# A change to a kernel

A Trainium2 kernel in raw Bass. Each change is traced through the code before it is run; then its result is given, and at the end why.

## The inputs

From the reference program:

~~~python
kernel_name = 'mk_xattn_ffn_d4_seqx_r4_7f59fb'
~~~

The reference program's inputs, by name, type and shape:

~~~text
x: float32 [4, 512, 512]
ctx_1024: float32 [4, 512, 256]
fside_BxSx2_0: float32 [4, 512, 2]
L0_xattn_in_proj_w: float32 [512, 256]
L0_xattn_conv_w: float32 [512, 4]
L0_xattn_conv_b: float32 [512]
L0_xattn_x_proj_w: float32 [48, 512]
L0_xattn_dt_proj_w: float32 [512, 16]
L0_xattn_dt_proj_b: float32 [512]
L0_xattn_A_log: float32 [512, 16]
L0_xattn_D: float32 [512]
L0_ffn_gate_W_packed: int32 [4096, 256]
L0_ffn_gate_scales: float32 [4096, 16]
L0_ffn_up_W_packed: int32 [4096, 256]
L0_ffn_up_scales: float32 [4096, 16]
L0_ffn_down_W_packed: int32 [512, 2048]
L0_ffn_down_scales: float32 [512, 128]
L1_xattn_Wq: float32 [512, 512]
L1_xattn_Wkv: float32 [256, 1024]
L1_xattn_Wout: float32 [512, 512]
L1_xattn_bout: float32 [512]
L1_ffn_w_gate: float32 [2048, 512]
L1_ffn_w_up: float32 [2048, 512]
L1_ffn_w_down: float32 [512, 2048]
L2_xattn_Wq: float32 [128, 256]
L2_xattn_bq: float32 [128]
L2_xattn_Wk: float32 [128, 256]
L2_xattn_bk: float32 [128]
L2_ffn_w1: float32 [2048, 512]
L2_ffn_g1: float32 [512]
L2_ffn_w2: float32 [2048, 512]
L2_ffn_g2: float32 [512]
L2_ffn_w3: float32 [512, 2048]
L2_ffn_g3: float32 [2048]
L3_xattn_in_proj_w: float32 [512, 256]
L3_xattn_conv_w: float32 [512, 1, 4]
L3_xattn_conv_b: float32 [512]
L3_xattn_x_proj_w: float32 [48, 512]
L3_xattn_dt_proj_w: float32 [512, 16]
L3_xattn_dt_proj_b: float32 [512]
L3_xattn_A_log: float32 [512, 16]
L3_xattn_D: float32 [512]
L3_ffn_W_gate: float32 [16, 512]
L3_ffn_W_qkv: float32 [1536, 512]
~~~

## The kernel

This version passes the check below. Parts that the changes do not touch are left out, as marked.

~~~python
from contextlib import ExitStack
import numpy as np
import concourse.bass as bass
from concourse import mybir
F32 = mybir.dt.float32
BF16 = mybir.dt.bfloat16
F16 = mybir.dt.float16
F32R = mybir.dt.float32r
I32 = mybir.dt.int32
ALU = mybir.AluOpType
ACT = mybir.ActivationFunctionType
AX = mybir.AxisListType
P = 128
B, L, D = 4, 512, 512
# ... lines 15 to 17 left out
KD = D // P
# ... lines 19 to 23 left out
        self.eng, self.sem, self.n, self.base = eng, sem, 0, 0
# ... lines 25 to 35 left out
        self.nc, self.ctx, self.count = nc, ctx, 0
# ... lines 37 to 39 left out
        self.ident = self.sb("ident", [P, P])
# ... lines 41 to 48 left out
    def sem(self, name):
        return self.nc.alloc_semaphore(name)
# ... lines 51 to 56 left out
        self.EB, self.R, self.N, self.TAPS = in_w.shape[0] // P, dt_w.shape[1], a_log.shape[1], conv_w.shape[1]
# ... lines 58 to 82 left out
def stage_start(chip, x, ctx_dram, weights):
    nc = chip.nc
    X, ctxT, ident = chip.X, chip.ctxT, chip.ident
    with ExitStack() as st:
        cn = chip.sb("ctx_rows", [P, NT, C], F32, st)
        pt = chip.ps("ctx_pt", [P, 2, 4, P], F32, st)
        s_c = chip.sem("start_ctx")
# ... lines 90 to 93 left out
        def _(sp):
            sp.dma_start(cn[:], ctx_dram.rearrange("b (t p) c -> p (b t) c", p=P)).then_inc(s_c, 16)
# ... lines 96 to 99 left out
        def _(pool):
            pool.memset(ident[:], 0.0).then_inc(s_one, 1)
# ... lines 102 to 105 left out
        def _(pe):
            pe.wait_ge(s_id, 1)
            pe.wait_ge(s_c, 16)
# ... lines 109 to 125 left out
        def _(dve):
            dve.wait_ge(s_id, 1)
            dve.tensor_copy(chip.identb[:], ident[:]).then_inc(s_idb, 1)
# ... lines 129 to 181 left out
def stage_mamba(chip, name, bc_dram, weights, then=None, given=None):
    nc, X, XN, ctxT, ident = chip.nc, chip.X, chip.XN, chip.ctxT, chip.ident
    EB, R, N, TAPS, W = weights.EB, weights.R, weights.N, weights.TAPS, weights.W
    EH = EB // 2
    FIRST, NB = 1 if given else 0, B + 1 if then else B
    NU = 2 * N
    with ExitStack() as st:
        def sb(n, shape, dt=F32):
            return chip.sb(f"{name}_{n}", shape, dt, st)
        def sem(n):
            return chip.sem(f"{name}_{n}")
        in_T, x_T, dt_T = sb("in_T", [P, KC, EB * P]), sb("x_T", [P, EB, W]), sb("dt_T", [R, EB * P])
        a_in, a_neg = weights.a_in, sb("a_neg", [P, EB, N])
        parked, bc_parked = then[1:] if then else given if given else (None, None)
# ... lines 196 to 200 left out
        xdbl, positive = sb("xdbl", [W, L]), XN[:, 3 * TB:4 * TB, :]
        u, delta, du = ([sb(f"{n}{i}", [P, EB, L]) for i in range(2)] for n in ("u", "delta", "du"))
        NH, NA, ND = 4, 3, 4
        dB = [sb(f"dB{i}", [P, EH, L])[:] for i in range(2)]
# ... lines 205 to 211 left out
        ps_y, ps_w = chip.ps(name + "_y", [P, EH, L], F32, st), chip.ps(name + "_w", [P, 2, L], F32, st)
# ... lines 213 to 216 left out
        def owned(n):
            return sum(own(i) for i in range(n))
# ... lines 219 to 221 left out
        s_wg, s_wgc, s_diag, s_park = sem("reweigh"), sem("reweigh_copied"), sem("diagonals"), sem("parked")
        s_given, s_gu = [sem(f"given{h}") for h in range(2)], sem("given_u")
        s_a, s_skip, s_pad = sem("a"), sem("skip"), sem("padded")
        s_x, s_xin, s_conv, s_u = sem("x_proj_in"), sem("xin"), sem("conv"), sem("u")
# ... lines 226 to 232 stand in the diff
        s_ad, s_ap = sem("added_first"), sem("added_second")
        s_z, s_y0, s_yt, s_add = sem("gate"), sem("y_start"), sem("y_transposed"), sem("added")
        s_yz = [sem("gated_first"), sem("gated_second")]
# ... lines 236 to 242 stand in the diff
        REWEIGH_LAG = 1 if given else 3
        DIAGONALS = {(0, 3 + e): e for e in range(EB)} if given else {(2, 20 + e): e for e in range(EB)} if then else {}
        def project_at(b):
            return (3, 4, 5, 6) if b < FIRST else PROJECT
# ... lines 247 to 253 stand in the diff
            for k in range(NU):
                here = []
                if b and k in TURN:
                    here.append(("turn", b - 1, TURN.index(k)))
                here += [("reweigh", b, i) for i in REWEIGH.get((b, k), ())]
                if b + 1 < NB:
                    if k in project_at(b):
                        here.append(("project", b + 1, project_at(b).index(k)))
                    if k in CONV:
                        here.append(("conv", b + 1, CONV.index(k)))
                    if k == XDBL:
# ... lines 265 to 270 stand in the diff
        PLACE = {item: n for n, item in enumerate(ITEMS)}
        def bank(*item):
            return ps_w[:, PLACE[item] % 2, :]
        @block.sync
        def _(sp):
            def park_or_load(i, h):
                part = parked[i][:, h * EH:(h + 1) * EH, :]
                here = (u, delta, du)[i][0][:, h * EH:(h + 1) * EH, :]
                if given:
                    sp.dma_start(here, part).then_inc(s_given[h] if i else s_gu, 16)
                else:
                    sp.dma_start(part, here).then_inc(s_park, 16)
# ... lines 283 to 290 left out
            if given:
# ... lines 292 to 301 left out
                    park_or_load(i, 1)
            for b in range(NB):
                if b >= FIRST:
                    sp.wait_ge(s_dblc, b + 1)
# ... lines 306 to 312 stand in the diff
                    sp.wait_ge(s_park, 96)
                    break
                if then and b == 1:
                    sp.wait_ge(s_wt, 1)
# ... lines 317 to 320 left out
        def first_weights(pe):
            pe.wait_ge(weights.s_rows, weights.ROWS)
            for k in range(KC):
                for e in range(EB):
                    m = pe.transpose(ps_w[:, k, e * P:(e + 1) * P], in_rows[:, e, k * P:(k + 1) * P], ident[:])
            for e in range(EB):
                m = pe.transpose(ps_y[:, 0, e * W:(e + 1) * W], x_rows[:, e * P:(e + 1) * P], ident[0:W, 0:W])
                m = pe.transpose(ps_y[0:R, 1, e * P:(e + 1) * P], dt_rows[:, e, :], ident[:])
            m.then_inc(s_wt, 1)
            pe.wait_ge(s_wc, 3)
            pe.wait_ge(s_skip, EB)
            pe.wait_ge(s_diag, EB * TAPS)
            pe.wait_ge(s_pad, 2)
# ... lines 334 to 340 stand in the diff
            def free_bank(n):
                if n < 2:
                    return
                kind, b, i = ITEMS[n - 2]
                if kind == "reweigh":
                    pe.wait_ge(s_wgc, i + 1)
                elif kind == "project":
                    pe.wait_ge(s_xin, b * EB + i + 1)
                elif kind == "conv":
                    pe.wait_ge(s_u, b * EB + i + 1)
                elif kind == "xdbl":
# ... lines 352 to 357 stand in the diff
                out = bank(kind, b, i)
                free_bank(PLACE[kind, b, i])
                if kind == "reweigh":
                    pe.wait_ge(nxt.s_rows, nxt.ROWS)
                    for e in range(EB):
                        cols = slice(e * P, (e + 1) * P)
                        if i < KC:
                            m = pe.transpose(out[:, cols], in_rows[:, e, i * P:(i + 1) * P], ident[:])
                        elif i == KC:
                            m = pe.transpose(out[:, e * W:(e + 1) * W], x_rows[:, cols], ident[0:W, 0:W])
                        else:
                            m = pe.transpose(out[0:R, cols], dt_rows[:, e, :], ident[:])
                    m.then_inc(s_wg, 1)
                elif kind == "project":
                    if i == 0 and b >= (FIRST if given else B):
# ... lines 373 to 376 left out
                    m.then_inc(s_x, 1)
                elif kind == "conv":
                    pe.wait_ge(s_xin, b * EB + i + 1)
                    if given:
                        pe.wait_ge(s_pad, 2)
                        pe.wait_ge(s_diag, EB * TAPS)
                    elif b == B:
# ... lines 384 to 386 left out
                    m.then_inc(s_conv, 1)
                elif kind == "xdbl":
                    pe.wait_ge(s_u, (b + 1) * EB)
                    for e in range(EB):
                        m = pe.matmul(out[0:W], x_T[:, e, :], u[b % 2][:, e, :], start=(e == 0), stop=(e == EB - 1))
                    m.then_inc(s_dbl, 1)
# ... lines 393 to 398 stand in the diff
                    for e in range(EB):
                        m = pe.transpose(out[:, e * P:(e + 1) * P], gate(b)[:, e, i * P:(i + 1) * P], ident[:])
                    m.then_inc(s_yt, 1)
            def y_start(b, h, j):
                if 2 * b + h:
                    pe.wait_ge(s_yz[j], 2 * b + h)
                elif given:
# ... lines 406 to 408 left out
                pe.matmul(ps_y[:, j, :], skip[:, h * EH + j, :], u[b % 2][:, h * EH + j, :],
                          start=True, stop=True).then_inc(s_y0, 1)
            def add_dve(n):
                pe.wait_ge(s_hd, n + 1)
                pe.matmul(ps_y[:, 0, :], ident[:], HD[n % NH], start=False, stop=True,
                          skip_group_check=True).then_inc(s_ad, 1)
            def add_pool(n):
# ... lines 416 to 419 left out
                pe.matmul(ps_y[:, 1, :], ident[:], HP[n % NH], start=False, stop=True,
                          skip_group_check=True).then_inc(s_ap, 1)
            for item in ITEMS[:BEFORE]:
# ... lines 423 to 440 left out
            for item in ITEMS[-TB:]:
                work(*item)
        @block.scalar
        def _(act):
# ... lines 445 to 451 stand in the diff
                act.copy(in_T[:], ps_w[:, 0:KC, :]).then_inc(s_wc, 1)
                act.copy(x_T[:], ps_y[:, 0, 0:EB * W].rearrange("p (e w) -> p e w", e=EB)).then_inc(s_wc, 1)
                act.copy(dt_T[:], ps_y[0:R, 1, :]).then_inc(s_wc, 1)
            act.wait_ge(s_pad, 2)
            def reweigh(b, i):
                act.wait_ge(s_wg, i + 1)
                out = bank("reweigh", b, i)
                if i < KC:
                    act.copy(in_T[:, i, :], out).then_inc(s_wgc, 1)
                elif i == KC:
                    act.copy(x_T[:], out[:, 0:EB * W].rearrange("p (e w) -> p e w", e=EB)).then_inc(s_wgc, 1)
                else:
                    act.copy(dt_T[:], out[0:R]).then_inc(s_wgc, 1)
            def copy_in(b, e):
                act.wait_ge(s_x, b * EB + e + 1)
                if b:
                    act.wait_ge(s_err, b)
                    act.wait_ge(s_conv, b * EB)
                act.copy(xin[:, e, TAPS - 1:], bank("project", b, e)).then_inc(s_xin, 1)
            def silu(b, e):
                act.wait_ge(s_conv, b * EB + e + 1)
# ... lines 473 to 479 stand in the diff
            def gates(b):
                act.wait_ge(norm.s_sh, 1)
                if b >= 2:
                    act.wait_ge(s_yt, TB * (b - 1))
# ... lines 484 to 487 left out
            def copy_xdbl(b):
                act.wait_ge(s_dbl, b + 1)
                if b > FIRST:
                    act.wait_ge(s_bcd, 16 * (b - FIRST))
                    act.wait_ge(s_dt, b * EB)
                act.copy(xdbl[:], bank("xdbl", b, 0)[0:W]).then_inc(s_dblc, 1)
# ... lines 494 to 500 stand in the diff
                               bias=small(b)[:, e, TAPS + 1:TAPS + 2]).then_inc(s_relu, 1)
            def exp_part(b):
                act.wait_ge(s_ab, (b + 1) * EB)
                act.wait_ge(s_conv, (b + 1) * EB)
                act.activation(xin[:, :, TAPS - 1:], delta[b % 2][:], ACT.Exp, scale=-1.0).then_inc(s_e, 1)
# ... lines 506 to 511 stand in the diff
                for e in range(EB):
                    silu(0, e)
                copy_xdbl(0)
                for e in range(EB):
                    step(0, e)
# ... lines 517 to 524 stand in the diff
                    if b < FIRST and k % N == 0:
                        act.wait_ge(s_given[k // N], 32)
                    if k == SILU[0]:
                        gates(b)
                    for i in REWEIGH.get((b, k - REWEIGH_LAG), ()):
                        reweigh(b, i)
                    if b + 1 < NB:
                        if k - LAG in project_at(b):
                            copy_in(b + 1, project_at(b).index(k - LAG))
                        if k in SILU:
                            for e in range(2):
                                silu(b + 1, 2 * SILU.index(k) + e)
                        if k - LAG == XDBL:
                            copy_xdbl(b + 1)
                        if k - LAG in STEP:
                            step(b + 1, STEP.index(k - LAG))
                        if k == EXP:
# ... lines 542 to 547 stand in the diff
                            act.wait_ge(s_sc, i - NA + 1)
                        act.activation(dA[:, i % NA, :], delta[b % 2][:, e, :], ACT.Exp,
# ... lines 550 to 575 stand in the diff
                    if n >= ND:
                        pool.wait_ge(s_sc, 2 * (n - ND + 1))
                    pool.tensor_tensor(dB[n % ND][:], du[b % 2][:, h * EH:(h + 1) * EH, :],
                                       BC[n % NS][:, 0:1, :].broadcast_to([P, EH, L]), ALU.mult).then_inc(s_dB, 1)
# ... lines 580 to 584 left out
        def _(dve):
            ch = Chain(dve, s_c)
# ... lines 587 to 589 left out
            def diagonals(e, values):
                for k in range(TAPS):
                    dve.tensor_scalar(taps[:, e, k, :], ident[:], values[:, e, k:k + 1], None, ALU.mult).then_inc(s_diag, 1)
            dve.wait_ge(weights.s_small, weights.SMALL)
            for e in range(EB):
                dve.tensor_scalar(skip[:, e, :], ident[:], weights.small[:, e, TAPS + 2:TAPS + 3], None,
                                  ALU.mult).then_inc(s_skip, 1)
# ... lines 597 to 604 stand in the diff
                ex, t = xin[:, :, TAPS - 1:], du[b % 2]
# ... lines 606 to 618 stand in the diff
                dve.wait_ge(s_z, EB * (b + 1))
                at = gate(b)[:, h * EH + j, :]
                dve.tensor_tensor(at, at, ps_y[:, j, :], ALU.mult).then_inc(s_yz[j], 1)
            def add_y(b, t):
                dve.wait_ge(s_yt, b * TB + t + 1)
                at = X[:, b * TB + t, :]
                dve.tensor_tensor(at, at, bank("turn", b, t), ALU.add).then_inc(s_add, 1)
            def first_scan(n):
# ... lines 627 to 631 left out
                dve.tensor_tensor_scan(ps_H[:], dA[:, 2 * n % NA, :], dB[n % ND][:, 0, :], 0.0,
                                       ALU.mult, ALU.add).then_inc(s_sc, 1)
            def second_scan(n, out):
# ... lines 635 to 637 left out
                elif n >= NH:
                    dve.wait_ge(s_ap, n - NH + 1)
                dve.tensor_tensor_scan(out, dA[:, (2 * n + 1) % NA, :], dB[n % ND][:, 1, :], 0.0,
                                       ALU.mult, ALU.add).then_inc(s_sc, 1)
# ... lines 642 to 648 left out
                dve.wait_ge(s_sc, 2 * n + 2)
                if n >= NH:
                    dve.wait_ge(s_ap, n - NH + 1)
                dve.tensor_tensor(HP[n % NH], ps_H[:], BC[n % NS][:, 1, :], ALU.mult).then_inc(s_ho, 1)
# ... lines 653 to 659 stand in the diff
                        norm.inverse(dve)
                    if (b, k) in DIAGONALS:
                        if then:
                            dve.wait_ge(nxt.s_small, nxt.SMALL)
                            dve.wait_ge(s_conv, B * EB)
                        diagonals(DIAGONALS[b, k], nxt.small)
                    if k % N in GATED and b * 2 + k // N:
                        gated(b * 2 + k // N - 1, GATED.index(k % N))
                    if b and k - 2 in TURN:
                        add_y(b - 1, TURN.index(k - 2))
# ... lines 670 to 677 stand in the diff
                        first_product(n)
                        second_scan(n, ps_H[:])
                        second_product(n)
                    else:
                        second_scan(n, HP[n % NH])
                        first_product(n)
            for j in range(EH):
# ... lines 685 to 687 left out
def transpose_norm(chip, name, xnT, preload=lambda sp: None):
    XN, ident = chip.XN, chip.ident
    with ExitStack() as st:
# ... lines 691 to 698 left out
        def _(pe):
            for t in range(NT):
                if t >= 8:
                    pe.wait_ge((s_a, s_d)[t % 2], (t - 8) // 2 + 1)
                for k in range(width):
                    m = pe.transpose(pt[:, t % 8, k * P:(k + 1) * P], XN[:, t, k * P:(k + 1) * P], ident[:])
                m.then_inc(s_t, 1)
        @block.scalar
        def _(act):
            for t in range(0, NT, 2):
                act.wait_ge(s_t, t + 1)
                act.copy(xnT[:, :, t * P:(t + 1) * P],
# ... lines 711 to 719 left out
def split_norm_transposed(chip, name, high, low, preload):
    XN, ident = chip.XN, chip.ident
    with ExitStack() as st:
# ... lines 723 to 728 left out
        def bank(t):
            return pt[:, t % 8, :].rearrange("p (k t) -> p k t", k=KD)
# ... lines 731 to 734 left out
        def _(pe):
            for t in range(NT):
# ... lines 737 to 739 left out
                for k in range(KD):
                    m = pe.transpose(pt[:, t % 8, k * P:(k + 1) * P], XN[:, t, k * P:(k + 1) * P], ident[:])
                m.then_inc(s_t, 1)
        @block.scalar
        def _(act):
            norm.root(act)
            norm.odd_rows(act)
            for t in range(NT):
                act.wait_ge(s_t, t + 1)
                act.activation(at(high, t), bank(t), ACT.Copy, scale=X_UP).then_inc(s_h, 1)
# ... lines 750 to 758 left out
def stage_ffn4(chip, name, parked, ternary, gate_w, gate_s, up_w, up_s, down_w, down_s):
    nc, X, XN, ctxT, ident = chip.nc, chip.X, chip.XN, chip.ctxT, chip.ident
    F = gate_w.shape[0]
    G = F // 512
# ... lines 763 to 767 left out
    with ExitStack() as st:
        def sb(n, shape, dt=F32):
            return chip.sb(f"{name}_{n}", shape, dt, st)
        def sem(n):
            return chip.sem(f"{name}_{n}")
# ... lines 773 to 777 left out
        def load(sp, g, first=False):
# ... lines 779 to 810 left out
        s_g, s_u, s_gel, s_int, s_dn = sem("gate"), sem("up"), sem("gelu"), sem("inter"), sem("down")
# ... lines 812 to 822 left out
        TURN_INTO = {(g, q): (g * 14 - 14 + 2 * (q - 9), 2) for g in range(1, G - 1) for q in range(9, SLOTS)}
# ... lines 824 to 828 left out
        def _(sp):
# ... lines 830 to 845 left out
            for g in range(G):
                for q in range(SLOTS):
# ... lines 848 to 852 left out
                    z, count = TURN_INTO.get((g, q), (0, 0))
# ... lines 854 to 863 left out
        def dve_decode(dve, g, step, parked_wait=False):
# ... lines 865 to 878 left out
            elif op == 2:
                dve.wait_ge(s_code, 2 * unit + 2)
                dve.tensor_scalar(sgn[i], sign[i], -0.25, 1.0, ALU.mult, ALU.add).then_inc(s_sgn, 1)
            elif op == 3:
                dve.tensor_scalar(mag[i][:], code, 2.0, -8.0, ALU.mult, ALU.add).then_inc(s_mag, 1)
            elif op == 4:
                dve.wait_ge(s_mag, 3 * unit + 1)
                dve.scalar_tensor_tensor(out=mag[i][:], in0=code, scalar=-2.0, in1=mag[i][:],
                                         op0=ALU.add, op1=ALU.max).then_inc(s_mag, 1)
# ... lines 888 to 891 left out
        def normed_scales(dve, g, gb, m):
# ... lines 893 to 900 left out
            dve.tensor_scalar(inv[:], power[:].bitcast(I32), -1.0, float((254 + W_UP) << 23), ALU.mult,
                              ALU.add).then_inc(s_pow, 1)
# ... lines 903 to 926 left out
        def _(pe):
            pe.sem_inc(s_dn, 2)
# ... lines 929 to 952 left out
            def group(g, gb, prepare, first=False):
                for q in range(SLOTS):
# ... lines 955 to 977 left out
                    product(ps_u[:], gb, 1, cols, toks).then_inc(s_u, 1)
# ... lines 979 to 991 left out
        def _(act):
            act.sem_inc(s_gel, 1)
            act.sem_inc(s_wt, 2)
            def group(g, gb, prepare, first=False):
                for q in range(SLOTS):
# ... lines 997 to 1012 left out
                    act.copy(ih[q % 2][:], inter).then_inc(s_ih, 1)
# ... lines 1014 to 1027 left out
        def _(pool):
            pool.sem_inc(s_V, 2)
# ... lines 1030 to 1053 left out
        def _(dve):
            dve.sem_inc(s_int, 1)
            dve.sem_inc(s_fold, 1)
            dve.sem_inc(s_lo, 2)
            dve.memset(ones[:], 1.0).then_inc(s_one, 1)
            def fold(g, tc):
# ... lines 1060 to 1063 left out
                dve.tensor_tensor(x, x, ps_acc[:], ALU.add).then_inc(s_fold, 1)
            def thresholds(j):
# ... lines 1066 to 1070 left out
                dve.tensor_scalar(th[:, j, 0:1], mean, small, factor, ALU.add, ALU.mult).then_inc(s_thr, 1)
# ... lines 1072 to 1087 left out
            def group(g, gb, prepare, first=False):
                for q in range(SLOTS):
                    n = g * SLOTS + q
                    dve.wait_ge(s_u, n + 1)
# ... lines 1092 to 1108 left out
                    if 1 <= g <= NT3 and q == 1:
                        dve.wait_ge(s_abs, PIECES * g)
                        dve.tensor_reduce(psum1[:, g - 1:g], part[:, g - 1, :], AX.X, ALU.add).then_inc(s_p1, 1)
                    if 1 <= g <= NT3 and q == 3:
                        thresholds(g - 1)
                    z, count = TURN_INTO.get((g, q), (0, 0))
# ... lines 1115 to 1136 left out
def stage_mix(chip, name, wq, bq, wk, bk):
    nc, X, XN, ctxT, ident = chip.nc, chip.X, chip.XN, chip.ctxT, chip.ident
    DH = wq.shape[0]
    with ExitStack() as st:
        def sb(n, shape, dt=F32):
            return chip.sb(f"{name}_{n}", shape, dt, st)
        def sem(n):
            return chip.sem(f"{name}_{n}")
# ... lines 1145 to 1154 left out
        s_qk, s_qc, s_e, s_top, s_exp, s_inv, s_att = (sem(n) for n in (
# ... lines 1156 to 1170 left out
        def _(pe):
            pe.sem_inc(s_t, 1)
# ... lines 1173 to 1185 left out
            with pe.Fori(0, B) as b:
# ... lines 1187 to 1193 left out
                for r in range(TB):
                    pe.matmul(ps_e[:, r, :], qkT[:, 0, r * P:(r + 1) * P], qkT[:, 1, :],
                              start=True, stop=True).then_inc(s_e, 1)
# ... lines 1197 to 1210 left out
        def _(act):
            act.sem_inc(s_tc, 2)
            act.wait_ge(s_w, 1)
            act.copy(wT[:].rearrange("p i k d -> p (i k d)"), ps_t[:, 0, 0:4 * DH]).then_inc(s_wc, 1)
# ... lines 1215 to 1230 left out
        def _(dve):
            dve.sem_inc(s_f, 2)
# ... lines 1233 to 1235 left out
            with dve.Fori(0, B) as b:
                for r in range(TB):
                    dve.wait_ge(s_e, b * TB + r + 1)
# ... lines 1239 to 1244 left out
                for l in range(TB):
                    dve.wait_ge(s_o, b * TB + l + 1)
                    x = X[:, bass.ds(b * TB + l, 1), :].rearrange("p o d -> p (o d)")
                    dve.tensor_tensor(x, x, ps_o[:, l % 2, :], ALU.add).then_inc(s_f, 1)
# ... lines 1249 to 1272 left out
    def load(self, sp, u, part=None):
# ... lines 1274 to 1285 left out
def attention_core(chip, name, hs, first, add, spare, out=None, parked=None, restore=None):
    nc, X, XN, ident, identb = chip.nc, chip.X, chip.XN, chip.ident, chip.identb
# ... lines 1288 to 1290 left out
    G = P // VP
    HH = H // 2
    NB = 3
    UB = U // B
    dst = X if add else XN
    with ExitStack() as st:
        def sb(n, shape, dt=F32):
            return chip.sb(f"{name}_{n}", shape, dt, st)
        def sem(n):
            return chip.sem(f"{name}_{n}")
# ... lines 1301 to 1310 left out
        NR = 3
# ... lines 1312 to 1315 left out
        def ps_m(n):
            bank = ps_a[0:2 * HH, (TB * HH * (n + 1) + (2 * G if n + 1 < 2 * U else 0)) % NR, 0:TB * P // 2]
# ... lines 1318 to 1348 left out
        def _(sp):
            def load(u):
                if u >= NB:
                    sp.wait_ge(s_pv, 2 * UG * (u - NB + 1) + 2)
                buffers[u % NB].load(sp, u)
            def max_rows(u, hh):
# ... lines 1355 to 1358 left out
                sp.dma_start(qS[u % NB][0][ROWS:R0, hh * HH:(hh + 1) * HH, :], hs.m[u, hh]).then_inc(s_ml, 16)
# ... lines 1360 to 1373 left out
        def _(pool):
# ... lines 1375 to 1385 left out
            pool.wait_ge(s_one, 2 * NB)
# ... lines 1387 to 1400 left out
        def _(pe):
# ... lines 1402 to 1410 left out
            def A(u, g, half, e, j):
# ... lines 1412 to 1415 left out
                if half == 0 and e == 0:
                    pe.wait_ge(s_in[i], 16 * NIN * (u // NB + 1))
# ... lines 1418 to 1490 left out
            pe.sem_inc(s_pv, 2)
            pe.sem_inc(s_yt, 1)
            if hs.causal:
                pe.wait_ge(s_mask, 2)
            for u in range(-1, U):
                if u == 0:
                    pe.wait_ge(s_one, 2 * NB)
# ... lines 1498 to 1510 left out
        def _(act):
# ... lines 1512 to 1517 left out
            def copy_group(g):
                act.wait_ge(s_pv, 2 * (g + 1) + 2)
                act.wait_ge(s_yt, g + 1)
                act.copy(yT[:], ps_v[:]).then_inc(s_yc, 1)
# ... lines 1522 to 1527 left out
            def copy_max(n):
# ... lines 1529 to 1531 left out
                act.copy(mrow[n % 2][:], ps_m(n).rearrange("p q t -> p (q t)")).then_inc(s_mc, 1)
            act.sem_inc(s_exp, NR)
# ... lines 1534 to 1547 left out
        def _(dve):
            dve.sem_inc(s_red, NR)
            dve.sem_inc(s_norm, 1)
# ... lines 1551 to 1559 left out
            def norm(u, ug):
# ... lines 1561 to 1563 left out
                dve.wait_ge(s_inv, (2 if add else 1) * g + 1)
# ... lines 1565 to 1567 left out
                if add:
                    dve.tensor_tensor(y[:], heads_y[:, :, :, 0:hd], f, ALU.mult).then_inc(s_inv, 1)
                    dve.wait_ge(s_inv, 2 * g + 2)
                    dve.tensor_tensor(out, out, y[:], ALU.add).then_inc(s_norm, 1)
# ... lines 1572 to 1597 left out
def rope_tables(chip, name, pos, freq, cosT, sinT, preload):
    nc, ident = chip.nc, chip.ident
# ... lines 1600 to 1602 left out
    with ExitStack() as st:
        def sb(n, shape, dt=F32):
            return chip.sb(f"{name}_{n}", shape, dt, st)
        def sem(n):
            return chip.sem(f"{name}_{n}")
# ... lines 1608 to 1612 left out
        s_ld, s_t, s_pc, s_a, s_ac, s_c, s_r = (sem(n) for n in ("ld", "t", "pos", "angle", "ac", "chain", "reduced"))
# ... lines 1614 to 1631 left out
        def _(act):
            act.wait_ge(s_t, 1)
            act.copy(posT[:], ps[0:A]).then_inc(s_pc, 1)
# ... lines 1635 to 1657 left out
def stage_attention(chip, name, hs, pos, freq, wq, wkv, wout, bout):
    nc, X, XN, ctxT, ident = chip.nc, chip.X, chip.XN, chip.ctxT, chip.ident
# ... lines 1660 to 1669 left out
    with ExitStack() as st:
        def sb(n, shape, dt=F32, c=st):
            return chip.sb(f"{name}_{n}", shape, dt, c)
        def sem(n):
            return chip.sem(f"{name}_{n}")
# ... lines 1675 to 1698 left out
        ITEMS = [(w, b, g) for b in range(B) for g in range(KD) for w in "qk"]
        block = st.enter_context(nc.Block())
        @block.sync
        def _(sp):
# ... lines 1703 to 1721 left out
            for i in range(2):
                sp.wait_ge(s_st[i], 16 * len(ITEMS) // 2)
# ... lines 1724 to 1774 left out
        def _(pool):
            for i in range(2):
                pool.memset(vrow[i][:, :, hs.hd:V], 1.0).then_inc(s_one, 1)
            for n in range(len(ITEMS)):
# ... lines 1779 to 1781 left out
                pool.tensor_tensor(rb[i][:], ra[i][:], rb[i][:], ALU.add).then_inc(s_ro, 1)
# ... lines 1783 to 1785 left out
        def _(act):
            act.wait_ge(s_one, 2)
            def copy_raw(n):
# ... lines 1789 to 1792 left out
                act.copy(raw[n % 2][:], ps[:, n % 2, :]).then_inc(s_raw, 1)
            copy_raw(0)
            for n in range(len(ITEMS)):
# ... lines 1796 to 1801 left out
                act.copy(parts[i][:, 0, :], rb[i][:]).then_inc(s_p1, 1)
                act.wait_ge(s_r1, n + 1)
                act.copy(parts[i][:, 1, :], ra[i][:]).then_inc(s_p2, 1)
# ... lines 1805 to 1814 left out
def out_projection(chip, name, wout, bout, s_back):
    nc, X = chip.nc, chip.X
    with ExitStack() as st:
# ... lines 1818 to 1838 left out
        def _(pool):
            pool.wait_ge(s_w, 32)
            pool.wait_ge(s_back, 16 * B)
            for t in range(NT):
                pool.tensor_tensor(X[:, t, :], X[:, t, :], bias[:], ALU.add).then_inc(s_b, 1)
        @block.vector
        def _(dve):
            for t in range(NT):
                dve.wait_ge(s_b, t + 1)
                dve.wait_ge(s_o, t + 1)
                dve.tensor_tensor(X[:, t, :], X[:, t, :], ps[:, t % 4, :], ALU.add).then_inc(s_f, 1)
def stage_routed_attention(chip, name, hs, w_gate, w_qkv, out):
    nc, X, XN, ident = chip.nc, chip.X, chip.XN, chip.ident
# ... lines 1852 to 1855 left out
    with ExitStack() as st:
        def sb(n, shape, dt=F32):
            return chip.sb(f"{name}_{n}", shape, dt, st)
        def sem(n):
            return chip.sem(f"{name}_{n}")
        wT, gT = sb("wT", [P, KD, 3 * D]), sb("gT", [P, KD, NH])
        with ExitStack() as s2:
# ... lines 1863 to 1866 left out
            s_w, s_t, s_c = sem("w"), sem("wt"), sem("wc")
# ... lines 1868 to 1873 left out
            def _(pe):
                pe.wait_ge(s_w, 32)
                for r in range(3 * KD):
                    if r >= 4:
                        pe.wait_ge(s_c, r - 3)
# ... lines 1879 to 1881 left out
                pe.wait_ge(s_c, 3 * KD - 3)
# ... lines 1883 to 1891 left out
            def _(act):
                norm.root(act)
                norm.odd_rows(act)
                for r in range(3 * KD):
                    act.wait_ge(s_t, r + 1)
                    act.copy(wT[:, :, r * P:(r + 1) * P],
                             ps[:, r % 4, :].rearrange("p (k n) -> p k n", k=KD)).then_inc(s_c, 1)
                act.wait_ge(s_t, 3 * KD + 1)
                act.copy(gT[:].rearrange("p k n -> p (k n)"), ps[:, 0, 0:KD * NH]).then_inc(s_c, 1)
# ... lines 1901 to 1913 left out
        s_g, s_ch, s_top, s_e = sem("g"), sem("chain"), sem("gtop"), sem("gexp")
# ... lines 1915 to 1918 left out
        ITEMS = [(b, g) for b in range(B) for g in range(KD + 1)]
        block = st.enter_context(nc.Block())
        @block.tensor
        def _(pe):
# ... lines 1923 to 1931 left out
            for b in range(B):
                for g in range(KD + 1):
                    n = b * (KD + 1) + g
                    if g < KD:
# ... lines 1936 to 1949 left out
                        if g:
# ... lines 1951 to 1954 left out
                            pe.transpose(ps_k[:, turn % TB * P:(turn % TB + 1) * P], kv[turn % 2][:, 0, 0:hd],
                                         ident[:]).then_inc(s_kt, 1)
                    else:
                        turn = b * TB + TB - 1
                        pe.wait_ge(s_kvr, turn + 1)
                        pe.transpose(ps_k[:, (TB - 1) * P:], kv[turn % 2][:, 0, 0:hd], ident[:]).then_inc(s_kt, 1)
# ... lines 1961 to 1967 left out
        def _(dve):
# ... lines 1969 to 1976 left out
            dve.wait_ge(s_e, 1)
# ... lines 1978 to 1987 left out
            def select(t):
# ... lines 1989 to 2000 left out
                dve.tensor_reduce(kv[i][:, :, 0:hd], sel[i][:].rearrange("p j h d -> p j d h"), AX.X,
                                  ALU.add).then_inc(s_kvr, 1)
# ... lines 2003 to 2017 left out
        def _(act):
            for b in range(B):
                act.wait_ge(s_gr, b + 1)
                act.copy(gate_rows[:, b, :], ps_kv[0:NH, b // 2, b % 2, :]).then_inc(s_gc, 1)
            act.wait_ge(s_top, 1)
            act.activation(gate[:], gate[:], ACT.Exp).then_inc(s_e, 1)
            for n, (b, g) in enumerate(ITEMS):
# ... lines 2025 to 2033 left out
                act.copy(parts[i][0:rows, 0, :], src).then_inc(s_p1, 1)
                act.wait_ge(s_r1, n + 1)
                act.copy(parts[i][0:rows, 1, :], rest[i][0:rows]).then_inc(s_p2, 1)
        @block.sync
        def _(sp):
# ... lines 2039 to 2056 left out
            for i in range(2):
                sp.wait_ge(s_st[i], 16 * len(ITEMS) // 2)
# ... lines 2059 to 2081 left out
def ternary_weights(chip, name, mats, first, wT, wscale, gained, peak, squares):
    nc = chip.nc
    with ExitStack() as st:
        def sb(n, shape, dt=F32):
            return chip.sb(f"{name}_{n}", shape, dt, st)
        def sem(n):
            return chip.sem(f"{name}_{n}")
# ... lines 2089 to 2099 left out
        s_ch, s_ln, s_t, s_cp = sem("chain"), sem("ln"), sem("t"), sem("copied")
# ... lines 2101 to 2133 left out
        def _(act):
            def copy(n):
                m, c, g = n // 16, n // 4 % 4, n % 4
                act.wait_ge(s_t, n + 1)
                if m < 2:
                    dst = wT[m][:, g, c * 512:(c + 1) * 512].rearrange("p (j k) -> p j k", j=4)
                else:
                    dst = wT[m][:, 4 * g:4 * g + 4, c * P:(c + 1) * P]
                act.copy(dst, ps[:, n % 4, 0:512].rearrange("p (j k) -> p j k", j=4)).then_inc(s_cp, 1)
# ... lines 2143 to 2150 left out
            if gained:
                act.wait_ge(s_ch, 4)
                act.activation(tmp[:, 3, :], tmp[:, 1, :], ACT.Ln).then_inc(s_ln, 1)
# ... lines 2154 to 2172 left out
        def _(dve):
# ... lines 2174 to 2203 left out
            if gained:
                dve.wait_ge(s_ln, 1)
# ... lines 2206 to 2208 left out
def quantised_input(chip, name, gained, wscale, m, squares, xqT, gsc):
# ... lines 2210 to 2216 left out
        return sum(pooled(i) for i in range(n))
    with ExitStack() as st:
        def sb(n, shape, dt=F32):
            return chip.sb(f"{name}_{n}", shape, dt, st)
        def sem(n):
            return chip.sem(f"{name}_{n}")
# ... lines 2223 to 2228 left out
        s_c, s_r, s_t, s_cp = sem("chain"), sem("r"), sem("t"), sem("copied")
# ... lines 2230 to 2237 left out
        def _(act):
# ... lines 2239 to 2241 left out
            for t in range(NT):
                for j in range(NX):
                    n = t * NX + j
                    act.wait_ge(s_t, n + 1)
                    act.copy(xqT[j][:, t], ps[:, n % 4, 0:D].rearrange("p (k t) -> p k t", k=KD)).then_inc(s_cp, 1)
# ... lines 2247 to 2256 left out
        def rounded(eng, n):
# ... lines 2258 to 2260 left out
            eng.tensor_scalar(xq[n % RING][:], r1[n % RING][:], MAGIC, -MAGIC, ALU.add, ALU.add).then_inc(
# ... lines 2262 to 2300 left out
def stage_bitffn(chip, name, mats, first, gains=None):
# ... lines 2302 to 2306 left out
    with ExitStack() as st0:
# ... lines 2308 to 2320 left out
        def sem(n):
            return chip.sem(f"{name}_{n}")
# ... lines 2323 to 2337 left out
        s_g, s_u, s_sig, s_h = sem("gate"), sem("up"), sem("act"), sem("h")
        s_hg, s_ss, s_rt, s_c, s_q = sem("h_gained"), sem("squares"), sem("root"), sem("chain"), sem("quantised")
# ... lines 2340 to 2349 left out
        def _(pe):
            pe.sem_inc(s_ht, 2)
            pe.sem_inc(s_d, 2)
            def gate_up(t):
                for c in range(NC):
                    n = t * NC + c
                    pe.wait_ge(s_sig, n + 1)
                    for m, (bank, sem_, j) in enumerate(((ps_g, s_g, 0), (ps_u, s_u, NX - 1))):
# ... lines 2358 to 2363 left out
                        i.then_inc(sem_, 1)
# ... lines 2365 to 2389 left out
        def _(act):
            act.sem_inc(s_sig, 2)
            act.sem_inc(s_hc, 1)
# ... lines 2393 to 2409 left out
            def copy_h(t, p):
                act.wait_ge(s_ht, t + 3)
                act.wait_ge(s_d, t + 1)
                act.copy(hqT[p][:], ps_h[:]).then_inc(s_hc, 1)
            if gains:
                act.wait_ge(s_ep, 1)
                act.sem_inc(s_ss, 1)
# ... lines 2417 to 2445 left out
        def _(dve):
            dve.sem_inc(s_h, 2)
# ... lines 2448 to 2531 left out
def build(nc, a, out):
    with ExitStack() as ctx:
        chip = Chip(nc, ctx)
        bc = nc.dram_tensor("bc_rows", (B, 32, L), F32).ap()
        ready = [nc.dram_tensor(f"ready_{n}", (P, 4, L), F32).ap() for n in ("u", "delta", "du")]
        bc_ready = nc.dram_tensor("bc_ready", (32, L), F32).ap()
# ... lines 2538 to 2555 left out
        with ExitStack() as held:
            chip.run(stage_mamba, "m3", bc, ScanWeights(chip, "m3", held, *mamba_args(a, "L3")),
                     given=(ready, bc_ready))
# ... lines 2559 to 2627 left out
~~~

## The check

Each version is built for the chip and then run in the instruction-level simulator with its race detector on. The run must end, and the outputs must be finite and agree with the reference within bounds. A version can fail by a data race, a semaphore race, a deadlock, NaN or inf, wrong values, a read of memory that it has not written, or a refusal by the build. The simulator fills memory that was never written with NaN and refuses most reads of bytes that still belong to an earlier tile. The race detector takes semaphore waits and drains, with what follows from them, as order. Queue order serves between TensorE's matmuls and transposes, except in the row-tile case below; on another engine it does not order a compute instruction's write after an earlier compute instruction's read, whatever the distance. It also counts as data races, when nothing orders them, two engines on one PSUM bank and 32-partition quadrant, reads included; two matmuls from different row tiles of one tiling mode into one bank and quadrant; and two Pool instructions in which different Q7 cores both read or both write the same 16 partitions, the cores being counted from each operand's start partition. A wait on an engine's compute instruction covers its earlier compute instructions. Most reads of SBUF or PSUM bytes last written under another tensor's name are refused, padding included.

## Change 1, to the kernel above

~~~diff
--- before.py
+++ after.py
@@ -226,7 +226,7 @@
         s_dbl, s_dblc, s_bcd = sem("xdbl"), sem("xdbl_copied"), sem("bc_stored")
         s_relu = sem("relu")
         s_dt, s_ab, s_e, s_ln = sem("dt"), sem("dt_abs"), sem("dt_exp"), sem("dt_ln")
-        s_c, s_err, s_log, s_del, s_du = sem("dve_chain"), sem("log_error"), sem("log"), sem("delta"), sem("du")
+        s_c, s_err, s_sum, s_del, s_du = sem("dve_chain"), sem("log_error"), sem("summed"), sem("delta"), sem("du")
         s_bc = [sem(f"bc_loaded{i}") for i in range(NS)]
         s_dA, s_dB, s_sc = sem("dA"), sem("dB"), sem("scanned")
         s_hd, s_hp, s_ho = sem("product_dve"), sem("product_pool"), sem("product_own")
@@ -236,7 +236,7 @@
         block = st.enter_context(nc.Block())
         GATED = (1, 3)
         PROJECT, TURN, CONV, XDBL, STEP = (0, 1, 2, 3), (5, 6, 11, 12), (7, 8, 9, 10), 13, (16, 17, 18, 19)
-        SILU, EXP, LOG, ERROR, ADD_ERROR, DELTA = (10, 13), 23, 24, 24, 26, 28
+        SILU, EXP, LOG, ERROR, SUM = (10, 13), 22, 23, 23, (23, 24, 25, 26)
         LAG = 3
         ROOT, INVERSE = 5, 7
         REWEIGH = {(0, 1): (0, 1), (0, 2): (2, 3)} if given else {(2, 22 + i): (i,) for i in range(4)} if then else {}
@@ -247,7 +247,7 @@
         ITEMS = []
         if not given:
             ITEMS += [("project", 0, e) for e in range(EB)] + [("conv", 0, e) for e in range(EB)]
-            ITEMS += [("xdbl", 0, 0)] + [("step", 0, e) for e in range(EB)]
+            ITEMS += [("xdbl", 0, 0)] + [("step", 0, e) for e in range(EB)] + [("sum", 0, e) for e in range(EB)]
         BEFORE = len(ITEMS)
         AT = {}
         for b in range(B):
@@ -265,6 +265,8 @@
                         here.append(("xdbl", b + 1, 0))
                     if k in STEP:
                         here.append(("step", b + 1, STEP.index(k)))
+                    if k in SUM:
+                        here.append(("sum", b + 1, SUM.index(k)))
                 AT[b, k] = here
                 ITEMS += here
         ITEMS += [("turn", B - 1, t) for t in range(TB)]
@@ -306,7 +308,8 @@
                     sp.dma_start(bc_parked if b == B else bc_dram[b], xdbl[R:W, :]).then_inc(s_bcd, 16)
                     sp.wait_ge(s_bcd, 16 * (b + 1 - FIRST))
                 if b == B:
-                    sp.wait_ge(s_du, NB)
+                    sp.wait_ge(s_du, NB * EB)
+                    sp.wait_ge(s_del, NB * EB)
                     for i in range(3):
                         for h in range(2):
                             park_or_load(i, h)
@@ -334,7 +337,7 @@
         @block.tensor
         def _(pe):
             if given:
-                for sem_, count in ((s_x, EB), (s_conv, EB), (s_dbl, 1), (s_dt, EB)):
+                for sem_, count in ((s_x, EB), (s_conv, EB), (s_dbl, 1), (s_dt, EB), (s_sum, EB)):
                     pe.sem_inc(sem_, count)
             else:
                 first_weights(pe)
@@ -352,6 +355,9 @@
                     pe.wait_ge(s_dblc, b + 1)
                 elif kind == "step":
                     pe.wait_ge(s_relu, b * EB + i + 1)
+                elif kind == "sum":
+                    pe.wait_ge(s_del, b * EB + i + 1)
+                    pe.wait_ge(s_du, b * EB + i + 1)
                 else:
                     pe.wait_ge(s_add, b * TB + i + 1)
             def work(kind, b, i):
@@ -393,6 +399,13 @@
                 elif kind == "step":
                     pe.wait_ge(s_dblc, b + 1)
                     pe.matmul(out, dt_T[:, i * P:(i + 1) * P], xdbl[0:R, :], start=True, stop=True).then_inc(s_dt, 1)
+                elif kind == "sum":
+                    pe.wait_ge(s_relu, (b + 1) * EB)
+                    pe.wait_ge(s_ln, b + 1)
+                    pe.wait_ge(s_err, b + 1)
+                    pe.matmul(out, ident[:], delta[b % 2][:, i, :], start=True, stop=False)
+                    pe.matmul(out, ident[:], du[b % 2][:, i, :], start=False, stop=False)
+                    pe.matmul(out, ident[:], positive[:, i, :], start=False, stop=True).then_inc(s_sum, 1)
                 else:
                     for j in range(EH):
                         pe.wait_ge(s_yz[j], 2 * (b + 1))
@@ -445,7 +458,7 @@
             act.wait_ge(weights.s_small, weights.SMALL)
             act.activation(a_neg[:], a_in[:], ACT.Exp).then_inc(s_a, 1)
             if given:
-                for sem_, count in ((s_xin, EB), (s_u, EB), (s_dblc, 1), (s_ab, EB), (s_relu, EB), (s_e, 1), (s_ln, 1)):
+                for sem_, count in ((s_xin, EB), (s_u, EB), (s_dblc, 1), (s_ab, EB), (s_relu, EB), (s_e, 1), (s_ln, 1), (s_del, EB)):
                     act.sem_inc(sem_, count)
             else:
                 act.wait_ge(s_wt, 1)
@@ -473,7 +486,7 @@
                 if b == B:
                     act.wait_ge(nxt.s_small, nxt.SMALL)
                 if b >= 2:
-                    act.wait_ge(s_du, b - 1)
+                    act.wait_ge(s_du, (b - 1) * EB)
                     act.wait_ge(s_y0, EB * (b - 1))
                 act.activation(u[b % 2][:, e, :], bank("conv", b, e), ACT.Silu,
                                bias=small(b)[:, e, TAPS:TAPS + 1]).then_inc(s_u, 1)
@@ -494,7 +507,7 @@
             def step(b, e):
                 act.wait_ge(s_dt, b * EB + e + 1)
                 if b:
-                    act.wait_ge(s_del, b)
+                    act.wait_ge(s_sum, b * EB)
                 act.activation(delta[b % 2][:, e, :], bank("step", b, e), ACT.Abs,
                                bias=small(b)[:, e, TAPS + 1:TAPS + 2]).then_inc(s_ab, 1)
                 act.activation(positive[:, e, :], bank("step", b, e), ACT.Relu,
@@ -506,6 +519,9 @@
             def log_part(b):
                 act.wait_ge(s_e, b + 1)
                 act.activation(delta[b % 2][:], xin[:, :, TAPS - 1:], ACT.Ln, bias=1.0).then_inc(s_ln, 1)
+            def copy_sum(b, e):
+                act.wait_ge(s_sum, b * EB + e + 1)
+                act.copy(delta[b % 2][:, e, :], bank("sum", b, e)).then_inc(s_del, 1)
             if not given:
                 for e in range(EB):
                     copy_in(0, e)
@@ -517,8 +533,10 @@
                 exp_part(0)
                 log_part(0)
                 norm.root(act)
+                for e in range(EB):
+                    copy_sum(0, e)
             for b in range(B):
-                act.wait_ge(s_del, b + 1)
+                act.wait_ge(s_del, (b + 1) * EB)
                 for k in range(NU):
                     if given and b == 0 and k == ROOT:
                         norm.root(act)
@@ -542,6 +560,8 @@
                             exp_part(b + 1)
                         if k == LOG:
                             log_part(b + 1)
+                        if k - LAG in SUM:
+                            copy_sum(b + 1, SUM.index(k - LAG))
                     for j in range(EH):
                         i, e = 2 * (b * NU + k) + j, k // N * EH + j
                         if i >= NA:
@@ -550,26 +570,15 @@
                                        scale=a_neg[:, e, k % N:k % N + 1]).then_inc(s_dA, 1)
         @block.gpsimd
         def _(pool):
-            def add_error(b):
-                pool.wait_ge(s_ln, b + 1)
-                pool.wait_ge(s_err, b + 1)
-                pool.tensor_tensor(delta[b % 2][:], delta[b % 2][:], du[b % 2][:], ALU.add).then_inc(s_log, 1)
             def product(n):
                 if own(n):
                     return
                 pool.wait_ge(s_sc, 2 * n + 2)
                 pool.tensor_tensor(HP[n % NH], HP[n % NH], BC[n % NS][:, 1, :], ALU.mult).then_inc(s_hp, 1)
-            if given:
-                pool.sem_inc(s_log, 1)
-            else:
-                add_error(0)
             for b in range(B):
                 for k in range(NU):
-                    if b + 1 < NB:
-                        if k == ADD_ERROR:
-                            add_error(b + 1)
                     n, h = b * NU + k, k // N
-                    pool.wait_ge(s_du, b + 1)
+                    pool.wait_ge(s_du, b * EB + (h + 1) * EH)
                     if b < FIRST and k % N == 0:
                         pool.wait_ge(s_given[h], 32)
                     pool.wait_ge(s_bc[n % NS], 16 * (n // NS + 1))
@@ -597,8 +606,8 @@
                 if not given:
                     diagonals(e, weights.small)
             if given:
-                for sem_ in (s_err, s_del, s_du):
-                    dve.sem_inc(sem_, 1)
+                for sem_, count in ((s_err, 1), (s_du, EB)):
+                    dve.sem_inc(sem_, count)
             dve.wait_ge(s_pad, 2)
             norm.moments(dve)
             def log_error(b):
@@ -606,13 +615,10 @@
                 dve.wait_ge(s_e, b + 1)
                 ch.step(dve.tensor_scalar(t[:], ex, 1.0, -1.0, ALU.add, ALU.add))
                 dve.tensor_tensor(t[:], ex, t[:], ALU.subtract).then_inc(s_err, 1)
-            def softplus(b):
-                dve.wait_ge(s_log, b + 1)
-                dve.wait_ge(s_relu, (b + 1) * EB)
-                dve.tensor_tensor(delta[b % 2][:], delta[b % 2][:], positive, ALU.add).then_inc(s_del, 1)
-                dve.wait_ge(s_del, b + 1)
-                dve.wait_ge(s_u, (b + 1) * EB)
-                dve.tensor_tensor(du[b % 2][:], delta[b % 2][:], u[b % 2][:], ALU.mult).then_inc(s_du, 1)
+            def times_u(b, e):
+                dve.wait_ge(s_sum, b * EB + e + 1)
+                dve.wait_ge(s_u, b * EB + e + 1)
+                dve.tensor_tensor(du[b % 2][:, e, :], bank("sum", b, e), u[b % 2][:, e, :], ALU.mult).then_inc(s_du, 1)
             def gated(half, j):
                 b, h = half // 2, half % 2
                 dve.wait_ge((s_ad, s_ap)[j], (half + 1) * N)
@@ -653,7 +659,8 @@
             if not given:
                 log_error(0)
                 norm.inverse(dve)
-                softplus(0)
+                for e in range(EB):
+                    times_u(0, e)
             for b in range(B):
                 for k in range(NU):
                     if given and b == 0 and k == INVERSE:
@@ -670,8 +677,8 @@
                     if b + 1 < NB:
                         if k == ERROR:
                             log_error(b + 1)
-                        if k == DELTA:
-                            softplus(b + 1)
+                        if k - 1 in SUM:
+                            times_u(b + 1, SUM.index(k - 1))
                     n = b * NU + k
                     first_scan(n)
                     if own(n):
~~~

### Trace

1. The hunks, in order.
- Semaphores: `s_log` goes and `s_sum` comes.
- Slots: EXP 22, LOG 23, ERROR 23, `SUM = (23, 24, 25, 26)`. ADD_ERROR and DELTA go.
- ITEMS gains `("sum", b, e)`, so it takes turns in the two banks of `ps_w`.
- sync: waits for `NB * EB` on `s_du` and `s_del` before parking.
- PE: presets `s_sum` when `given`, adds a `free_bank` case, and adds three matmuls per sum item, reading `delta`, `du` and `positive`.
- ACT: `s_del` preset; the `silu` and batch-loop waits rescaled, and `step` now waits on `s_sum`; `copy_sum` reads the sum bank and writes `delta`; called in the prologue and at `k - LAG in SUM`.
- Pool: `add_error` goes; its product loop now waits `b * EB + (h + 1) * EH` on `s_du`.
- DVE: `softplus` goes; `times_u` reads the sum bank and `u` and writes `du`; called in the prologue and at `k - 1 in SUM`.

2. Size and operands. `ps_w` is [P, 2, L] fp32 with L = 512, so each slot is 2048 bytes, one bank. A sum item writes [128, 512], which fits. The group runs start True, False, False with stop on the last, back to back on PE. No other item enters that bank inside the group. `times_u` has one PSUM input and one SBUF input, which VectorE allows. `copy_sum` goes from PSUM to SBUF on ScalarE. The operands are legal.

3. Are the inputs of the sum ready? PE waits `s_relu >= (b+1)*EB`, `s_ln >= b+1` and `s_err >= b+1`. These cover `positive`, the Ln result in `delta`, and the log error in `du`. For b = 0 that is 4, 1, 1. The removed Pool waits on `s_ln` and `s_err` and the removed DVE wait on `s_relu` have all moved to PE. `times_u` keeps the wait on `s_u`.

4. Can the result writes clobber PE's reads? `copy_sum` writes `delta[b%2][:, e, :]` after `s_sum >= b*EB+e+1`, which the last matmul of that item raises. `times_u` writes `du[...][:, e, :]` after the same count. Each touches slice e only, while later items read slices above e. The next `step(b+1)` overwrites `positive` only after `s_sum >= (b+1)*EB`. That closes the write-after-read.

5. Does the bank get reused too early? The next item in the same bank is n+2, and `free_bank` waits both `s_del` and `s_du` to `b*EB+i+1`. PE therefore does not overwrite while either reader is still at work.

6. How do the two readers stand to each other? For item (0, e) in the prologue, ACT runs:
`act.wait_ge(s_sum, b * EB + e + 1)` then `act.copy(delta[b % 2][:, e, :], bank("sum", b, e))`.
DVE runs:
`dve.wait_ge(s_sum, b * EB + e + 1)`, a wait on `s_u`, then `dve.tensor_tensor(du..., bank("sum", b, e), ...)`.
With e = 0 both wait for `s_sum >= 1` and then read the same `ps_w[:, PLACE % 2, :]` on all 128 partitions. `s_u >= 1` was met long before, by `silu(0, 0)`. DVE does not wait on `s_del`, and ACT does not wait on `s_du` in this stretch. `norm.root` and `norm.inverse` stand before these calls. Whatever they exchange, it orders at most ACT's root before DVE's `times_u`, and `copy_sum` is issued after the root. The two accesses are unordered.

7. Could PE's waits separate them indirectly? Item e = 2 waits for both readers of e = 0, and so orders that pair against the later item. It puts nothing between the two reads of e = 0. For e = 0 and e = 1 PE need not wait on either reader first.

8. Does the steady state order them? Take b = 0, item (1, 0), with N = 16 and NU = 32, the value that slots up to 29 point to. DVE reads at k = 24, before `first_scan(24)`. ACT copies at k = 26, before its own dA of 26. The last dA of k = 25 is i = 51 and waits `s_sc >= 51 - 4 + 1 = 48`, which the scans of n = 23 complete. Those stand before `times_u(1, 0)`. Count 49 would be the first to cover `times_u`, and ACT has not waited for it. In the other direction, DVE at k = 24 has not waited for ACT past the dA of k = 23. The pair is open here too. The last one, e = 3, has DVE at k = 27 and ACT at k = 29. The dA of k = 28 is i = 57 and waits 54, the scans through n = 26, again before the read at 27.

9. Does the rule cover two reads? The Trainium skill's PSUM page says any two different engines on one bank and 32-partition quadrant collide, ScalarE read with VectorE read included, and that colliding readers mostly get wrong data. The check counts reads as well. This is therefore a conflict.

10. Is a deadlock met first? Prologue: beyond the inputs of step 3, PE's sums 0 and 1 need only the banks of steps 2 and 3, released by `s_relu`. Sums 2 and 3 need `copy_sum` and `times_u` of 0 and 1, which wait only on `s_sum`. No cycle. Steady state: sum 2 at k = 25 needs `copy_sum(…, 0)` at ACT k = 26, which needs DVE finished only through k = 23. DVE at 26 then waits for sum 2, so no cycle shows.

11. The tight case is b = 2 with `then`: the items run rw0, rw1, sum0, rw2, sum1, rw3, sum2, sum3. sum0 needs reweigh 0 copied at ACT k = 25, which needs `s_sc >= 46`, DVE through k = 22. rw3 needs rw2, at ACT k = 27, hence DVE through k = 24. sum3 needs rw3, at ACT k = 28, hence DVE through k = 25, while DVE waits for sum3 only at k = 27. No cycle appears. The PE loop with its add lag, lines 423 to 440, is left out.

12. Counts when `given`: PE adds 4 to `s_sum`, ACT 4 to `s_del`, DVE 4 to `s_du`. Batch 1's first item then raises 5, and `times_u(1, 0)` waits 5. Pool at b = 0, h = 0 waits 2, and at h = 1 waits 4. The bases agree. In the parking path, `s_du` and `s_del` reach NB*EB = 20, so both arrays are complete before they are stored.

13. Weighing. The arithmetic, counts and bank release hold on the printed lines. What fails is that ScalarE and VectorE both read one PSUM bank after one semaphore count, with no order between them. It arises on every sum item, from the first prologue of a scan stage without `given`, whatever the timing. The forecast is a data race in the form of a PSUM bank conflict.

Verdict before the run: it fails with a data race (chance of passing: 4 in 100).

### Result

The version failed with a data race.

~~~text
PsumBankConflict: PSUM bank conflict (core 0): DVE READ(m0_w) and the earlier Activation READ(m0_w) both use PSUM bank 3, partitions 0-31, and nothing orders them: the earlier instruction is Activation instruction #33 and engine DVE is only synchronized with Activation instructions through #32.
Prior Instruction I-1888 : ACT TensorCopy wait:S[m0_summed]>=1 out=[dt.float32@m0_delta0_set:[[2048, 128], [1, 512]]] in=[dt.float32@m0_w_set+512:[[1024, 128], [1, 512]]]  update:S[m0_delta]++1
Current Instruction I-3516 : DVE TensorTensor wait:S[m0_u]>=1 out=[dt.float32@m0_du0_set:[[2048, 128], [1, 512]]] in=[dt.float32@m0_w_set+512:[[1024, 128], [1, 512]], dt.float32@m0_u0_set:[[2048, 128], [1, 512]]] op=AluOpType.mult  update:S[m0_du]++1
~~~

## Trying a fix

Step 6 found this. `m0_w_set+512` is the slot of sum 0; Activation #33 is `copy_sum(0, 0)`, and DVE is synchronized only through #32. `times_u` needs ACT's `s_del` count before reading. DVE goes second because ACT's copies come later in slot order but need only earlier scans.

~~~diff
--- before.py
+++ after.py
@@ -617,5 +617,5 @@
                 dve.tensor_tensor(t[:], ex, t[:], ALU.subtract).then_inc(s_err, 1)
             def times_u(b, e):
-                dve.wait_ge(s_sum, b * EB + e + 1)
+                dve.wait_ge(s_del, b * EB + e + 1)
                 dve.wait_ge(s_u, b * EB + e + 1)
                 dve.tensor_tensor(du[b % 2][:, e, :], bank("sum", b, e), u[b % 2][:, e, :], ALU.mult).then_inc(s_du, 1)
~~~

`s_del` follows ACT's read, which itself waited for `s_sum`, so one wait orders DVE after both PE and ACT. Presets agree. The new risk is deadlock: ACT's copy in slot k needs scans through k - 3, while DVE waits in slot k - 2, having finished exactly those. With `then`, the reweigh copies stay within the same margin. The left-out PE loop and any second fault hidden by the first remain the doubt. Chance of passing: 86 in 100.

The patched version deadlocked.

~~~text
DeadlockException: Deadlock detected!
simulate(): machine quiescent with 22 timeline(s) still parked — deadlock:
  core 0 I-2050: parked on SemWait { wait: SyncWait { sync_type: semaphore, id: 150, ant_name: Some("m0_scanned"), wait_mode: sem_ge_imm, wait_value: Some(49), wait_reg: None }, receive_overhead_ns: 8 }
  core 0 I-2052: parked on DeviceAcquire { device: Engine { engine: Activation, component: WAIT_STAGE }, role: OTHER, parts: DeviceParts { mask: 65535, mode: 0 } }
  core 0 I-2054: parked on DeviceAcquire { device: Engine { engine: Activation, component: WAIT_STAGE }, role: OTHER, parts: DeviceParts { mask: 65535, mode: 0 } }
  core 0 I-2056: parked on DeviceAcquire { device: Engine { engine: Activation, component: WAIT_STAGE }, role: OTHER, parts: DeviceParts { mask: 65535, mode: 0 } }
[cut]
~~~

### A second try, on top of the first

The first try named the right fault but chose the wrong direction: its patch made a cycle. `NH, NA, ND = 4, 3, 4` makes NA 3; step 8, and the first forecast with it, counted 4. Activation's wait for 49 on `m0_scanned` is therefore i = 51, as 51 - 3 + 1 = 49: the second `dA` of slot 25. Count 49 is `first_scan(24)`, which DVE issues only after `times_u(1, 0)`. That now waits for `copy_sum(1, 0)`, which ACT issues in slot 26, behind the stuck `dA`. The message's end is cut. The repair here orders the reads the other way: `times_u` returns to `s_sum`, and `copy_sum` waits for `s_du`. By slot 26 ACT has already waited for `first_scan(24)`, hence for that read; the prologue alone gains an order.

~~~diff
--- before.py
+++ after.py
@@ -521,5 +521,5 @@
                 act.activation(delta[b % 2][:], xin[:, :, TAPS - 1:], ACT.Ln, bias=1.0).then_inc(s_ln, 1)
             def copy_sum(b, e):
-                act.wait_ge(s_sum, b * EB + e + 1)
+                act.wait_ge(s_du, b * EB + e + 1)
                 act.copy(delta[b % 2][:, e, :], bank("sum", b, e)).then_inc(s_del, 1)
             if not given:
@@ -617,5 +617,5 @@
                 dve.tensor_tensor(t[:], ex, t[:], ALU.subtract).then_inc(s_err, 1)
             def times_u(b, e):
-                dve.wait_ge(s_del, b * EB + e + 1)
+                dve.wait_ge(s_sum, b * EB + e + 1)
                 dve.wait_ge(s_u, b * EB + e + 1)
                 dve.tensor_tensor(du[b % 2][:, e, :], bank("sum", b, e), u[b % 2][:, e, :], ALU.mult).then_inc(s_du, 1)
~~~

`s_du` follows DVE's read, which waited for `s_sum`, so ACT's copy is ordered after PE and DVE alike. DVE waits for no copy of the same item. The preset of four on `s_du` keeps the counts when `given`. With `then` and NA of 3, sum0 needs ACT slot 25, hence `first_scan(23)`, counted from the start of the batch, before DVE waits in slot 24; the later items fit as closely. The left-out add lag on PE is the main remaining risk. Chance of passing: 79 in 100.

The patched version passed the check.

The run confirms the read order and no deadlock in the simulator; it was not run on a chip, and the other hunks were not proven alone. The patch cures the race; it gives up the prologue's overlapping reads. Try 1's "need only earlier scans" is false: slot 26 needs `first_scan(24)`, which then stood behind DVE's wait. So is its "needs scans through k - 3": the copy in slot k also needs the `first_scan` of slot k - 2. Its "needs ACT's `s_del` count" is too strong: `s_du` before the copy served.

## Why change 1 failed

The check's text and the Trainium skill's PSUM page decide the race: two engines on one bank and quadrant conflict, reads included. `free_bank` orders only a later PE item. The cure holds because the increment of `s_du` sits on the reading `tensor_tensor`.

For the deadlock the rule is that each engine issues in order: a wait must not need an increment that stands behind a wait for this engine's own later work.

The result on a chip can be harmed: that page measured `PSUM_COLLISION` and mostly wrong data for such reads when they overlap. Both readers wait for one count, so overlap is possible (not run). In the passing kernel `softplus` and `add_error` worked on SBUF operands, so no sum was read from PSUM.

The trace in hindsight. Step 6 decided it, with step 9's rule. The code has `NH, NA, ND = 4, 3, 4`, so NA is 3.

Step 8, "51 - 4 + 1 = 48", "ACT has not waited for it", "waits 54", "The pair is open here too": the waits are 49 and 55. These are `first_scan(24)` and `first_scan(27)`, issued after the matching `times_u`, so steady-state pairs are ordered.

Step 10, "only through k = 23": through `first_scan(24)`. Its "wait only on `s_sum`" leaves out the wait of `times_u` on `s_u`, which is met by then.

Step 11, "`s_sc >= 46`, DVE through k = 22", "through k = 24", "through k = 25": counted from the start of the batch, 47, `first_scan(23)`; then `first_scan(25)` and `first_scan(26)`. Still no cycle.

Step 13, "arises on every sum item": only the four prologue items.

The PE loop stays unseen; the patched version's pass shows no deadlock.

To carry over. When a change makes two engines access one PSUM bank and 32-partition quadrant, reads included, look for a wait that orders the two accesses against each other, not only against the next writer. Check prologue and steady state separately, using the ring depth the code sets, and put the new wait in the direction that the steady state already has.
